# A change to a kernel

A Trainium2 kernel in raw Bass. Each change is traced through the code before it is run; then its result is given, and at the end why.

## The inputs

From the reference program:

~~~python
kernel_name = 'mk_prb_d1_jaxref_r8_6be1d0'
_drawn_inputs = setup_inputs
def setup_inputs(seed: int=0):
    np.random.seed(seed)
    _w = jnp.asarray
    def _L0_attn_setup():
        import jax, jax.numpy as jnp
        import numpy as np
        import math
        HIDDEN = 128
        HEADS = 16
        HEAD_DIM = HIDDEN // HEADS
        B, S = (2, 256)
        def _xavier(key, shape):
            fan_in, fan_out = (shape[1], shape[0])
            limit = math.sqrt(6.0 / (fan_in + fan_out))
            return jax.random.uniform(key, shape, jnp.float32, -limit, limit)
        key = jax.random.key(seed)
        ks = jax.random.split(key, 5)
        x = jax.random.normal(ks[0], (B, S, HIDDEN), jnp.float32)
        Wq = _xavier(ks[1], (HIDDEN, HIDDEN))
        Wk = _xavier(ks[2], (HIDDEN, HIDDEN))
        Wv = _xavier(ks[3], (HIDDEN, HIDDEN))
        Wo = _xavier(ks[4], (HIDDEN, HIDDEN))
        bq = jnp.zeros((HIDDEN,), jnp.float32)
        bk = jnp.zeros((HIDDEN,), jnp.float32)
        bv = jnp.zeros((HIDDEN,), jnp.float32)
        bo = jnp.zeros((HIDDEN,), jnp.float32)
        return {'x': x, 'Wq': Wq, 'bq': bq, 'Wk': Wk, 'bk': bk, 'Wv': Wv, 'bv': bv, 'Wo': Wo, 'bo': bo}
    _L0_attn_in = _L0_attn_setup()
    def _L0_ffn_setup():
        import jax, jax.numpy as jnp
        import numpy as np
        key = jax.random.key(seed)
        k1, k2, k3 = jax.random.split(key, 3)
        B, T, D, E = (4, 256, 128, 8)
        x = jax.random.normal(k1, (B, T, D), dtype=jnp.float32)
        gate_w = jax.random.normal(k2, (E, D), dtype=jnp.float32) * (1.0 / np.sqrt(D))
        bound = float(np.sqrt(6.0 / (D + D)))
        We = jax.random.uniform(k3, (E, D, D), dtype=jnp.float32, minval=-bound, maxval=bound)
        return {'x': x, 'gate_w': gate_w, 'We': We}
    _L0_ffn_in = _L0_ffn_setup()
    _d = {'L0_attn_x': _L0_attn_in['x'], 'L0_attn_Wq': _L0_attn_in['Wq'], 'L0_attn_bq': _L0_attn_in['bq'], 'L0_attn_Wk': _L0_attn_in['Wk'], 'L0_attn_bk': _L0_attn_in['bk'], 'L0_attn_Wv': _L0_attn_in['Wv'], 'L0_attn_bv': _L0_attn_in['bv'], 'L0_attn_Wo': _L0_attn_in['Wo'], 'L0_attn_bo': _L0_attn_in['bo'], 'L0_ffn_gate_w': _L0_ffn_in['gate_w'], 'L0_ffn_We': _L0_ffn_in['We']}
    _x0 = _d['L0_attn_x']
    _d['L0_attn_x'] = jax.random.normal(jax.random.fold_in(jax.random.key(seed), 1), (32, 256, 128), dtype=_x0.dtype)
    del _x0
    return _d
def setup_inputs(seed=0):
    import zlib
    import numpy as np
    out = dict(_drawn_inputs(seed))
    spreads = {'L0_attn_bq': (0.0, 0.582),
     'L0_attn_bk': (0.0, 0.8),
     'L0_attn_bv': (0.0, 0.1),
     'L0_attn_bo': (0.0, 0.1)}
    factors = {}
    for name, (base, spread) in spreads.items():
        noise = np.random.default_rng([zlib.crc32(name.encode()), seed]).standard_normal(out[name].shape)
        drawn = base * np.exp(spread * noise) if base else spread * noise
        out[name] = jnp.asarray(drawn.astype(out[name].dtype))
    for name, factor in factors.items():
        out[name] = (out[name] * factor).astype(out[name].dtype)
    return out
~~~

## The kernel

This version passes the check below. Parts that the changes do not touch are left out, as marked.

~~~python
from contextlib import ExitStack
import concourse.bass as bass
from concourse import mybir
FP32 = mybir.dt.float32
BF16 = mybir.dt.bfloat16
FP32R = mybir.dt.float32r
U32 = mybir.dt.uint32
ALU = mybir.AluOpType
ACT = mybir.ActivationFunctionType
AX = mybir.AxisListType
NSEQ, S, D = 32, 256, 128
H, HD = 16, 8
# ... lines 13 to 19 stand in the diff
ZERO_ROWS = HD
MASK_ROW = MAX_ROW + ZERO_ROWS
STEPS = 3
MASK_ROWS = -(-P // STEPS)
ALL_ROWS = MASK_ROW + MASK_ROWS
HALF = P // 2
HG = 4
NG = H // HG
ITEMS = 3 * NG
LAG = 4
VW = 32
VGRP = 3
OW = HD + 1
VG = D + E
EH = 4
# ... lines 35 to 44 left out
class Seq:
# ... lines 46 to 50 left out
    def n(self):
        return self.i * NB + self.c
    @property
    def buf(self):
        return self.c % NB
    @property
    def turn(self):
        return self.i + self.c // NB
# ... lines 59 to 61 left out
def upto(seq, per=1, k=None, unit=1):
    return 0 if seq.none else (seq.n * per + (per if k is None else k)) * unit
def bass_block(nc, x, wq, wk, bq, bk, wv, bv, wo, bo, gate, we, out):
    ctx = ExitStack()
    with ctx:
        def sb(name, shape, dt=FP32):
            return ctx.enter_context(nc.sbuf_tensor(name, shape, dt))
        def sbs(name, shape, dt=FP32, n=NB):
# ... lines 70 to 74 left out
        def sems(*names):
            return [sem(n) for n in names]
# ... lines 77 to 97 left out
        xnT_hl = sbs("xnT_hl", [P, 2, S], FP32R)
# ... lines 99 to 109 left out
        xnT_high = sb("xnT_high", [P, S])
# ... lines 111 to 132 left out
        res = sb("res", [P, QT, D])
        oT = sb("oT", [P, 2, S])
        rden = sb("rden", [P, QT, H])
        o_sb = sb("o_sb", [P, QT, D])
        oTn = sb("oTn", [P, S])
        score_ps = [pb(f"score_ps{b}") for b in range(2)]
        scoreT_ps = [pb(f"scoreT_ps{b}") for b in range(2)]
        oT_ps = pb("oT_ps")
        m0, m1, m2 = pb("m0"), pb("m1"), pb("m2")
        moe_ps = [m1, m2]
        scratch = [nc.dram_tensor(f"scratch{b}", [3 * PARTS, P, S], BF16, kind="Internal").ap() for b in range(NB)]
        ld_qk, ld_w, ld_we, ld_bias, pool_const, dve_const, pe_bias, dve_bias = sems(
            "ld_qk", "ld_w", "ld_we", "ld_bias", "pool_const", "dve_const", "pe_bias", "dve_bias")
        act_stack, dve_stack, dve_fill, dve_zero, dve_weights, act_weights = sems(
            "act_stack", "dve_stack", "dve_fill", "dve_zero", "dve_weights", "act_weights")
        pool_steps, ld_zero = sems("pool_steps", "ld_zero")
        dma_x = sems(*(f"dma_x{b}" for b in range(NB)))
        dma_scratch_q, dma_scratch_k = sems("dma_scratch_q", "dma_scratch_k")
        dma_stack, dma_max, dma_out = sems("dma_stack", "dma_max", "dma_out")
        dve_stats, dve_mv, pool_eps, pool_rstd, dve_xn = sems("dve_stats", "dve_mv", "pool_eps", "pool_rstd", "dve_xn")
        pe_xnT, act_xnT, dve_halves, act_high, pool_xb = sems("pe_xnT", "act_xnT", "dve_halves", "act_high", "pool_xb")
        pe_qk, act_part1, dve_rest, act_part2, pool_part3 = sems("pe_qk", "act_part1", "dve_rest", "act_part2", "pool_part3")
        pe_score, dve_max, dve_mpart, pe_mT, act_mT = sems("pe_score", "dve_max", "dve_mpart", "pe_mT", "act_mT")
        pe_vg, act_v, dve_gap, act_gate, dve_gate = sems(
            "pe_vg", "act_v", "dve_gap", "act_gate", "dve_gate")
        pe_scoreT, act_exp, pe_pv, act_oT = sems("pe_scoreT", "act_exp", "pe_pv", "act_oT")
        pe_moe, dve_lower, act_upper, pool_sum = sems("pe_moe", "dve_lower", "act_upper", "pool_sum")
        pe_o, dve_den, dve_o, pe_oTn, act_oTn, pe_y, dve_out = sems(
            "pe_o", "dve_den", "dve_o", "pe_oTn", "act_oTn", "pe_y", "dve_out")
# ... lines 162 to 173 stand in the diff
            with eng_fori(0, LOOPS) as i:
                for u in range(NB):
                    slot(Seq(i, LOOP0 + u), LOOP0 + u)
            for s in range(LOOP0 + NB * LOOPS, NSEQ + 2):
                slot(Seq(0, s), s)
        def has(s, k):
            return 0 <= s + k < NSEQ
        def behind(t, s, n):
            k = -1 if n >= LAG else -2
            return (t + k, (n - LAG) % ITEMS) if has(s, k) else (None, None)
        block = ctx.enter_context(nc.Block())
        @block.sync
        def _(sp):
            sp.dma_start(x_sb[0][:], x_t[0]).then_inc(dma_x[0], 16)
            sp.dma_start(wqk_sb[:, 0, :], wq).then_inc(ld_qk, 16)
            sp.dma_start(wqk_sb[:, 1, :], wk).then_inc(ld_qk, 16)
            sp.dma_start(bqk_sb[:, 0:1], bq.unsqueeze(1)).then_inc(ld_qk, 16)
            sp.dma_start(bqk_sb[:, 1:2], bk.unsqueeze(1)).then_inc(ld_qk, 16)
            sp.dma_start(wvg_sb[:, 0:D], wv).then_inc(ld_w, 16)
            sp.dma_start(wvg_sb[:, D:VG], gate).then_inc(ld_w, 16)
            sp.dma_start(wo_sb[:], wo).then_inc(ld_w, 16)
            sp.dma_start(bv_sb[:], bv.unsqueeze(1)).then_inc(ld_w, 16)
            sp.dma_start(bias_out[:], bo.unsqueeze(0).to_broadcast([P, D])).then_inc(ld_bias, 16)
            sp.wait_ge(pool_const, 1)
            for b in range(NB):
                sp.dma_start(scratch[b][PARTS], zeros[:]).then_inc(ld_zero, 16)
            def store(fin):
                sp.wait_ge(dve_out, upto(fin))
                sp.dma_start(out_t[fin.n], out_sb[:]).then_inc(dma_out, 16)
# ... lines 203 to 221 stand in the diff
                    sp.dma_start(scr[2 * PARTS + 1:].rearrange("a r t -> r a t"), parts[:, 1, 0:PARTS - 1]).then_inc(dma_scratch_k, 16)
                    sp.wait_ge(pool_part3, upto(pre, per=2, k=1))
                    sp.dma_start(scr[0:PARTS].rearrange("a r t -> r a t"), parts[:, 0]).then_inc(dma_scratch_q, 16)
                    sp.wait_ge(pool_part3, upto(pre, per=2))
                    sp.dma_start(scr[PARTS + 1:2 * PARTS + 1].rearrange("a r t -> r a t"), parts[:, 1]).then_inc(dma_scratch_k, 16)
# ... lines 227 to 235 stand in the diff
                    sp.wait_ge(dma_scratch_q, upto(pre, unit=16))
                    for r in range(PARTS):
                        n = PART_ROWS + (ZERO_ROWS if r == PARTS - 1 else 0)
                        sp.dma_start(qs[r * PART_ROWS:r * PART_ROWS + n], rows[0:n]).then_inc(dma_stack, 16)
                    sp.wait_ge(dma_scratch_k, upto(pre, per=2, unit=16))
                    for r in range(PARTS):
                        turned = PART_ROWS + ZERO_ROWS + r * HD
                        sp.dma_start(ks[r * PART_ROWS:(r + 1) * PART_ROWS],
                                     rows[turned:turned + PART_ROWS]).then_inc(dma_stack, 16)
            over_slots(sp.Fori, slot)
            store(Seq(0, NSEQ - 1))
            sp.wait_ge(dma_out, upto(Seq(0, NSEQ - 1), unit=16))
        @block.gpsimd
        def _(pool):
            g = nc.gpsimd
            g.memset(zeros[:], 0.0).then_inc(pool_const, 1)
            g.memset(minus_half[:], -0.5).then_inc(pool_const, 1)
            g.memset(ident[:], 0.0).then_inc(pool_const, 1)
            g.memset(ident_b[:], 0.0).then_inc(pool_const, 1)
            g.memset(q_steps[:], 0.0).then_inc(pool_const, 1)
            g.memset(k_steps[:], 0.0).then_inc(pool_const, 1)
            g.iota(expert_no[:], pattern=[[1, E]], base=0, channel_multiplier=0,
                   allow_small_or_imprecise_dtypes=True).then_inc(pool_const, 1)
            pool.wait_ge(pool_const, CONSTS)
            for i in range(STEPS):
                g.affine_select(out=k_steps[:], in_=k_steps[:], compare_op=ALU.is_gt, fill=B_STEPS[i],
                                base=1 + i - STEPS * MASK_ROW, pattern=[[-1, P]], channel_multiplier=STEPS).then_inc(pool_steps, 1)
# ... lines 263 to 266 left out
            g.affine_select(out=k_steps[:], in_=k_steps[:], compare_op=ALU.is_ge, fill=1.0,
                            base=-MASK_ROW, pattern=[[0, P]], channel_multiplier=1).then_inc(pool_steps, 1)
            for m in (ident, ident_b):
                g.affine_select(out=m[:], in_=m[:], compare_op=ALU.not_equal, fill=1.0, base=0,
                                pattern=[[-1, P]], channel_multiplier=1).then_inc(pool_const, 1)
            def part3(pre, c):
                pool.wait_ge(act_part2, upto(pre, per=2, k=c + 1))
                pool.wait_ge(dma_scratch_q, upto(pre + (-1), unit=16))
                pool.wait_ge(dma_scratch_k, upto(pre + (-1), per=2, unit=16))
                g.tensor_tensor(parts[:, c, 2, :], rest[:, c, :], parts[:, c, 1, :], ALU.subtract).then_inc(pool_part3, 1)
            def sum_tile(m, q):
                pool.wait_ge(dve_lower, upto(m, per=2, k=q + 1))
                pool.wait_ge(act_upper, upto(m, per=2, k=q + 1))
                g.tensor_tensor(fours[:, :, q, :], lower[:, :, q, :], upper[:, :, q, :], ALU.add).then_inc(pool_sum, 1)
            def slot(t, s):
# ... lines 282 to 290 stand in the diff
                        g.tensor_tensor(pairs[:], fours[:, 0:2], fours[:, 2:4], ALU.add).then_inc(pool_sum, 1)
                    if n == 6 and has(s, -2):
# ... lines 293 to 300 stand in the diff
                        g.tensor_scalar(var_eps[:], mv[:, :, 1], 1.0, EPS, ALU.mult, ALU.add).then_inc(pool_eps, 1)
                        pool.wait_ge(pool_eps, upto(nxt))
                        g.tensor_tensor(rstd[:], var_eps[:], minus_half[:], ALU.pow).then_inc(pool_rstd, 1)
                    if n == 8 and has(s, -2):
                        m = t + (-2)
                        pool.wait_ge(pool_sum, upto(m, per=RESULT, k=FOURS))
                        pool.wait_ge(pool_xb, upto(m))
                        pool.wait_ge(dve_out, upto(m + (-1)))
                        g.tensor_tensor(res[:], mixed[:], xb[m.buf][:], ALU.add).then_inc(pool_sum, 1)
                    if n == 9 and has(s, 0):
                        pool.wait_ge(dma_x[t.buf], 16 * (t.turn + 1))
                        if s == 0:
                            pool.wait_ge(dve_bias, 1)
                        g.tensor_tensor(xb[t.buf][:], x_sb[t.buf][:],
# ... lines 315 to 319 left out
        def _(act):
# ... lines 321 to 337 left out
            def take_values(t, s):
                act.wait_ge(pe_vg, upto(t))
                act.wait_ge(dve_gate, upto(t + (-1), per=WEIGHT, k=INDEX))
                a.copy(logits[:], m1[:, 0:QT * VG].rearrange("p (q c) -> p q c", q=QT)[:, :, D:VG])
                act.wait_ge(pe_pv, upto(t + (-NB), per=NG))
                if s < NB:
                    act.wait_ge(dve_fill, 1 + s)
                for q in range(QT):
                    v = vaug[t.buf][:, q].rearrange("p h c -> p (h c)")
# ... lines 347 to 350 left out
                    a.copy(dst, src[:, 0:n3 * HD].rearrange("p (j c d) -> p j c d", j=VGRP, d=HD))
                    ins = a.copy(vaug[t.buf][:, q, n3:H, 0:HD], src[:, n3 * HD:D].rearrange("p (c d) -> p c d", d=HD))
                ins.then_inc(act_v, 1)
            def part1(pre):
                act.wait_ge(pe_qk, upto(pre))
                act.wait_ge(dma_scratch_q, upto(pre + (-1), unit=16))
                act.wait_ge(dma_scratch_k, upto(pre + (-1), per=2, unit=16))
                for c in range(2):
                    ins = a.activation(parts[:, c, 0, :], m2[:, c * S:(c + 1) * S], ACT.Identity, bias=bqk_sb[:, c:c + 1])
                ins.then_inc(act_part1, 1)
            def part2(pre, c):
                act.wait_ge(dve_rest, upto(pre, per=2, k=c + 1))
                a.copy(parts[:, c, 1, :], rest[:, c, :]).then_inc(act_part2, 1)
            def upper_experts(m, q):
                act.wait_ge(pe_moe, upto(m, per=4, k=2 * q + 2))
                act.wait_ge(dve_gate, upto(m, per=WEIGHT))
                act.wait_ge(pool_sum, upto(m + (-1), per=RESULT, k=q + 1))
                for e in range(EH):
                    ins = a.activation(upper[:, e, q, :], m2[:, e * D:(e + 1) * D], ACT.Copy,
                                       scale=weight[m.buf][:, q, EH + e:EH + e + 1])
                ins.then_inc(act_upper, 1)
            def slot(t, s):
                for n in range(ITEMS):
                    if n == 1 and has(s, -1):
                        m = t + (-1)
# ... lines 376 to 391 stand in the diff
                    if n == 11 and has(s, -1):
                        upper_experts(t + (-1), 1)
# ... lines 394 to 401 stand in the diff
                        act.wait_ge(pe_o, upto(fin + (-1)))
                        a.copy(oT[:].rearrange("p r t -> p (r t)"), oT_ps[:]).then_inc(act_oT, 1)
                    if n == 5 and has(s, 0):
                        act.wait_ge(dve_gap, upto(t))
                        a.activation(egap[:], gap[:], ACT.Exp).then_inc(act_gate, 1)
                    if n == 10 and has(s, -2):
                        fin = t + (-2)
                        act.wait_ge(pe_oTn, upto(fin))
                        act.wait_ge(pe_y, upto(fin + (-1)))
                        a.copy(oTn[:], m0[:, 0:S]).then_inc(act_oTn, 1)
                    if n == 6 and has(s, -1):
                        upper_experts(t + (-1), 0)
            def fill_keys(b):
# ... lines 415 to 425 stand in the diff
            a.activation(table_load[:], minus_half[:], ACT.Exp)
            act.wait_ge(ld_qk, 16 * NQK)
            act.wait_ge(dve_weights, 1)
            a.copy(wqk_hl[:, 0], w_high[:, 0:2]).then_inc(act_weights, 1)
            over_slots(act.Fori, slot, between)
        @block.vector
        def _(dve):
            v = nc.vector
            n3 = VGRP * HG
            def take_max(t, n):
                dve.wait_ge(pe_score, upto(t, per=ITEMS, k=n + 1))
                grp, j = n // 3, n % 3
                if j == 0:
                    o, w = negmax[t.buf][:, 0, HG * grp:HG * grp + HG], HG
                else:
                    h0 = HG * grp + 2 * (j - 1)
                    o, w = negmax[t.buf][:, 1, h0:h0 + 2], 2
                v.tensor_reduce(o, score_ps[n % 2][:].rearrange("p (h k) -> p h k", h=w),
                                axis=AX.X, op=ALU.max, negate=True).then_inc(dve_max, 1)
            def gates(t, k):
# ... lines 446 to 474 left out
                if k == WEIGHT:
                    dve.wait_ge(dve_gate, upto(t, per=WEIGHT, k=SHARE))
                    dve.wait_ge(pe_moe, upto(t + (-NB), per=4))
                    ins = v.tensor_tensor(weight[t.buf][:], share[:, :, 0], share[:, :, 1], ALU.add)
                ins.then_inc(dve_gate, 1)
            def lower_experts(m, q):
                dve.wait_ge(pe_moe, upto(m, per=4, k=2 * q + 1))
                dve.wait_ge(dve_gate, upto(m, per=WEIGHT))
                dve.wait_ge(pool_sum, upto(m + (-1), per=RESULT, k=q + 1))
                v.tensor_tensor(lower[:, :, q, :], m1[:].rearrange("p (e m) -> p e m", e=EH),
                                weight[m.buf][:, q, 0:EH].unsqueeze(2).to_broadcast([P, EH, D]),
                                ALU.mult).then_inc(dve_lower, 1)
            def max_parts(t, k):
                if k == 0:
                    dve.wait_ge(dve_max, upto(t, per=ITEMS))
                    dve.wait_ge(pe_mT, upto(t + (-1)))
                    ins = v.tensor_copy(mparts[:, :, 0, :], negmax[t.buf][:])
                else:
                    dve.wait_ge(dve_mpart, upto(t, per=4, k=k))
                if k == 1:
                    ins = v.tensor_tensor(mrest[:], negmax[t.buf][:], mparts[:, :, 0, :], ALU.subtract)
# ... lines 496 to 505 left out
            def low_half(full, high, low):
                return v.tensor_tensor(low, full, high, ALU.subtract)
            def halve_input(nxt, k):
                if k == 0:
                    dve.wait_ge(act_xnT, upto(nxt))
                    dve.wait_ge(act_high, upto(nxt + (-1)))
                    high_half(xnT[nxt.buf][:], xnT_high[:]).then_inc(dve_halves, 1)
                else:
                    dve.wait_ge(dve_halves, upto(nxt, per=2, k=1))
                    dve.wait_ge(pe_moe, upto(nxt + (-NB), per=4))
                    low_half(xnT[nxt.buf][:], xnT_high[:], xnT_hl[nxt.buf][:, 1]).then_inc(dve_halves, 1)
            def slot(t, s):
                fin = t + (-2)
                for n in range(ITEMS):
                    if has(s, 0):
# ... lines 521 to 528 stand in the diff
                            v.scalar_tensor_tensor(rest[:, c, :], m2[:, c * S:(c + 1) * S], bqk_sb[:, c:c + 1],
                                                   parts[:, c, 0, :], ALU.add, ALU.subtract).then_inc(dve_rest, 1)
                    if n == 4 and has(s, 0):
                        gates(t, INDEX)
                    if n == 5 and has(s, 0):
                        gates(t, FLOAT)
                    if n == 5 and has(s, -1):
                        lower_experts(t + (-1), 0)
# ... lines 537 to 557 stand in the diff
                        low_half(wqk_sb[:], w_high[:, 0:2], wqk_hl[:, 1]).then_inc(dve_weights, 1)
                    if n == 7 and has(s, 0):
                        gates(t, FIRST)
                    if n == 8 and has(s, 0):
                        gates(t, SECOND)
                    if n == 8 and has(s, -2):
                        dve.wait_ge(pe_o, upto(fin))
                        for q in range(QT):
                            first, last = outputs(q)
                            v.reciprocal(rden[:, q, 0:n3].rearrange("p (j c) -> p j c", c=HG), first[:, :, :, HD])
                            ins = v.reciprocal(rden[:, q, n3:H], last[:, :, HD])
                        ins.then_inc(dve_den, 1)
                    if n == 9 and has(s, -2):
                        dve.wait_ge(dve_den, upto(fin))
                        dve.wait_ge(pe_oTn, upto(fin + (-1)))
                        for q in range(QT):
                            first, last = outputs(q)
                            rd = rden[:, q, :].unsqueeze(2).to_broadcast([P, H, HD])
                            v.tensor_tensor(o_sb[:, q, 0:n3 * HD].rearrange("p (j c d) -> p j c d", j=VGRP, d=HD),
                                            first[:, :, :, 0:HD],
                                            rd[:, 0:n3, :].rearrange("p (j c) d -> p j c d", c=HG), ALU.mult)
# ... lines 579 to 586 stand in the diff
                            ins = v.tensor_scalar(xn[:, q, :], x_sb[nxt.buf][:, q, :], mv[:, q, 0:1], rstd[:, q:q + 1],
                                                  ALU.subtract, ALU.mult)
                        ins.then_inc(dve_xn, 1)
                    if n == 9 and has(s, -1):
                        lower_experts(t + (-1), 1)
                    if n == 10 and has(s, 0):
                        gates(t, SHARE)
                if has(s, 0):
# ... lines 595 to 606 stand in the diff
                    dve.wait_ge(pe_y, upto(fin))
                    dve.wait_ge(pool_sum, upto(fin, per=RESULT))
                    dve.wait_ge(dma_out, upto(fin + (-1), unit=16))
                    v.tensor_tensor(out_sb[:].rearrange("p q d -> p (q d)"), m0[:, 0:S],
                                    res[:].rearrange("p q d -> p (q d)"), ALU.add).then_inc(dve_out, 1)
            def fill_vaug(b):
                v.memset(vaug[b][:], 0.0).then_inc(dve_zero, 1)
                dve.wait_ge(dve_zero, 2 + b)
                for q in range(QT):
                    vv = vaug[b][:, q].rearrange("p h c -> p (h c)")
                    v.memset(bass.AP(tensor=vv.tensor, offset=vv.offset + HD,
                                     ap=[list(vv.ap[0]), [HG * VW + OW, VGRP], [VW, HG]]), 1.0)
                    ins = v.memset(vaug[b][:, q, n3:H, HD], 1.0)
                ins.then_inc(dve_fill, 1)
            def fill_queries(b):
# ... lines 622 to 631 stand in the diff
                    v.tensor_scalar(bv_wide[:], bv_wide[:], bv_sb[:], None, ALU.add).then_inc(dve_const, 1)
                    fill_vaug(0)
                    dve.wait_ge(pe_bias, 1)
                    dve.wait_ge(ld_bias, 16)
# ... lines 636 to 642 stand in the diff
                    dve.wait_ge(dve_weights, 3)
                    low_half(we_sb[:], w_high[:], we_hl[:, 1]).then_inc(dve_weights, 1)
            v.memset(bv_wide[:], 0.0).then_inc(dve_zero, 1)
            over_slots(dve.Fori, slot, between)
        @block.tensor
        def _(pe):
            tn = nc.tensor
            def by_halves(o, high, low, other_high, other_low):
                for first, l, r in ((True, high, other_high), (False, high, other_low), (False, low, other_high)):
                    ins = tn.matmul(o, l, r, start=first, stop=l is low)
                return ins
            def score_item(t, n):
                grp, j = n // 3, n % 3
                if n >= 2:
                    pe.wait_ge(dve_max, upto(t, per=ITEMS, k=n - 1))
                else:
                    pe.wait_ge(dve_max, upto(t + (-1), per=ITEMS, k=ITEMS + n - 1))
                if n == 0:
                    pe.wait_ge(dma_stack, upto(t, unit=16 * NSTACK))
                ps = score_ps[n % 2][:]
                qs, ks = qstack[t.buf], kstack[t.buf]
                if j == 0:
                    for c in range(HG):
                        h = HG * grp + c
                        ins = tn.matmul(ps[:, c * P:(c + 1) * P], qs[0:ALL_ROWS, h, 0:P], ks[0:ALL_ROWS, h, 0:P],
                                        start=True, stop=True)
                else:
                    for c in range(2):
                        h = HG * grp + 2 * (j - 1) + c
                        for q, top in ((0, MAX_ROW), (1, ALL_ROWS)):
                            ins = tn.matmul(ps[:, c * S + q * P:c * S + (q + 1) * P], qs[0:top, h, P:S],
                                            ks[0:top, h, q * P:(q + 1) * P], start=True, stop=True)
                ins.then_inc(pe_score, 1)
            def scoreT_item(f, n):
                grp, j = n // 3, n % 3
                if n >= 2:
                    pe.wait_ge(act_exp, upto(f, per=ITEMS, k=n - 1))
                else:
                    pe.wait_ge(act_exp, upto(f + (-1), per=ITEMS, k=ITEMS + n - 1))
                if n == 0:
                    pe.wait_ge(dma_max, upto(f, unit=16))
                ps = scoreT_ps[n % 2][:]
                qs, ks = qstack[f.buf], kstack[f.buf]
                if j < 2:
                    for c in range(2):
                        h = HG * grp + 2 * j + c
                        for q, top in ((0, ALL_ROWS), (1, MAX_ROW + PARTS)):
                            ins = tn.matmul(ps[:, c * S + q * P:c * S + (q + 1) * P], ks[0:top, h, 0:P],
                                            qs[0:top, h, q * P:(q + 1) * P], start=True, stop=True)
                else:
                    for c in range(HG):
                        h = HG * grp + c
                        ins = tn.matmul(ps[:, c * P:(c + 1) * P], ks[0:ALL_ROWS, h, P:S], qs[0:ALL_ROWS, h, P:S],
                                        start=True, stop=True)
                ins.then_inc(pe_scoreT, 1)
            def values(f, grp):
# ... lines 699 to 702 left out
                pr, va = probs[grp % 2], vaug[f.buf]
                c0 = S if grp == NG - 1 else 0
                for q in range(QT):
                    for c in range(HG):
                        h = HG * grp + c
                        quad = slice(32 * c, 32 * c + 32)
                        o = oT_ps[quad, c0:c0 + S] if q == 0 else oT_ps[quad, c0 + P:c0 + S]
                        i = pr[:, 0:3:2, c, :] if q == 0 else pr[:, 1, c, :]
                        ins = tn.matmul(o, va[:, q, h, :], i, start=q == 0 and grp in (0, NG - 1),
                                        stop=q == 1 and grp in (NG - 2, NG - 1), skip_group_check=True)
                ins.then_inc(pe_pv, 1)
            def experts(m, s, d):
                q, up = d // 2, d % 2
                if d == 0:
                    if has(s, 0):
                        pe.wait_ge(act_v, upto(m + 1))
# ... lines 719 to 726 stand in the diff
                    pe.wait_ge(dve_lower, upto(m, per=2, k=1))
                if d == 3:
                    pe.wait_ge(act_upper, upto(m, per=2, k=1))
                if s == 1 and d == 0:
                    pe.wait_ge(dve_weights, 4)
                    pe.wait_ge(act_weights, 2)
                cols = slice(q * P, (q + 1) * P)
                by_halves(moe_ps[up][:], xnT_hl[m.buf][:, 0, cols], xnT_hl[m.buf][:, 1, cols],
# ... lines 735 to 749 stand in the diff
                            pe.wait_ge(act_v, upto(t))
                        for q in range(QT):
# ... lines 752 to 758 stand in the diff
                        for q in range(QT):
                            ins = tn.matmul(m1[:, q * VG:(q + 1) * VG], xnT[t.buf][:, q * P:(q + 1) * P], wvg_sb[:],
                                            start=True, stop=True)
                        ins.then_inc(pe_vg, 1)
                    if n == 1 and has(s, -1):
                        pe.wait_ge(dve_mpart, upto(mix, per=4))
                        if s == 1:
                            pe.wait_ge(dve_bias, 1)
                        pe.wait_ge(dve_out, upto(fin + (-1)))
                        stand_alone(pe, pe_passed)
                        mTp = m0[:].bitcast(BF16)
                        for q in range(QT):
                            ins = tn.transpose(mTp[0:PARTS * H, q * P:(q + 1) * P],
                                               mparts[:, q].rearrange("p a h -> p (a h)"), ident_b[:])
                        ins.then_inc(pe_mT, 1)
                    if n == 3 and has(s, -2):
                        values(fin, NG - 2)
                    if n in (9, 11) and has(s, -1):
                        values(mix, (n - 9) // 2)
                    if n in EXPERT_STEPS and has(s, -1):
                        experts(mix, s, EXPERT_STEPS.index(n))
                    if n == 10 and has(s, -2):
                        pe.wait_ge(dve_o, upto(fin))
                        for q in range(QT):
                            ins = tn.transpose(m0[:, q * P:(q + 1) * P], o_sb[:, q, :], ident[:])
                        ins.then_inc(pe_oTn, 1)
                    if f and has(s, 0):
# ... lines 786 to 796 stand in the diff
                            ins = by_halves(m2[:, c * S:(c + 1) * S], wqk_hl[:, 0, c], wqk_hl[:, 1, c],
                                            xnT_hl[pre.buf][:, 0], xnT_hl[pre.buf][:, 1])
                        ins.then_inc(pe_qk, 1)
                    if n == 7 and has(s, -2):
                        pe.wait_ge(act_oT, upto(fin))
                        if has(s, -1):
                            pe.wait_ge(act_mT, upto(mix))
                        else:
                            pe.wait_ge(dve_out, upto(fin + (-1)))
                        for q in range(QT):
                            for r in range(2):
                                c = (q * 2 + r) * P
                                ins = tn.transpose(m0[:, c:c + P], oT[:, r, q * P:(q + 1) * P], ident[:])
                        ins.then_inc(pe_o, 1)
                    if n == 11 and has(s, -2):
                        pe.wait_ge(act_oTn, upto(fin))
# ... lines 813 to 848 left out
~~~

## The check

Each version is built for the chip and then run in the instruction-level simulator with its race detector on. The run must end, and the outputs must be finite and agree with the reference within bounds. A version can fail by a data race, a semaphore race, a deadlock, NaN or inf, wrong values, a read of memory that it has not written, or a refusal by the build. The simulator fills memory that was never written with NaN and refuses most reads of bytes that still belong to an earlier tile.

## Change 1, to the kernel above

~~~diff
--- before.py
+++ after.py
@@ -13,7 +13,8 @@
 E = 8
 P = 128
 QT = S // P
-NB = 3
+NB = 4
+PRE, NXT = 2, 3
 PARTS = 3
 PART_ROWS = PARTS * HD
 MAX_ROW = PARTS * PART_ROWS
@@ -162,12 +163,12 @@
         dve_passed, pe_passed, sp_passed, pool_passed = sems("dve_passed", "pe_passed", "sp_passed", "pool_passed")
         NSTACK = 6
         NQK, NW, CONSTS = 4, 4, 7
-        LOOP0 = 3
+        LOOP0 = 4
         LOOPS = (NSEQ - 2 - LOOP0) // NB
         x_t = x.rearrange("(s q p) d -> s p q d", q=QT, p=P)
         out_t = out.rearrange("(s q p) d -> s p q d", q=QT, p=P)
         def over_slots(eng_fori, slot, between=None):
-            for s in range(-2, LOOP0):
+            for s in range(-NXT, LOOP0):
                 slot(Seq(0, s), s)
                 if between:
                     between(s)
@@ -203,19 +204,19 @@
             def slot(t, s):
                 if has(s, -3):
                     store(t + (-3))
-                if has(s, 2) and s > -2:
-                    nxt = t + 2
+                if has(s, NXT) and s > -NXT:
+                    nxt = t + NXT
                     sp.wait_ge(dve_xn, upto(nxt + (-NB)))
                     sp.wait_ge(pool_xb, upto(nxt + (-NB)))
                     sp.dma_start(x_sb[nxt.buf][:], x_t[nxt.n]).then_inc(dma_x[nxt.buf], 16)
-                if s == -1:
+                if s == -2:
                     sp.dma_start(we_sb[:], we.rearrange("e d m -> d e m")).then_inc(ld_we, 16)
                 if has(s, -1):
                     m = t + (-1)
                     sp.wait_ge(act_mT, upto(m))
                     sp.dma_start(qstack[m.buf][MAX_ROW:MAX_ROW + PARTS], mT[:]).then_inc(dma_max, 16)
-                if has(s, 1):
-                    pre, last = t + 1, t + (1 - NB)
+                if has(s, PRE):
+                    pre, last = t + PRE, t + (PRE - NB)
                     scr = scratch[pre.buf]
                     sp.wait_ge(act_part1, upto(pre))
                     sp.wait_ge(act_part2, upto(pre, per=2))
@@ -227,9 +228,9 @@
                     sp.wait_ge(pe_scoreT, upto(last, per=ITEMS))
                     sp.wait_ge(pe_score, upto(last, per=ITEMS))
                     stand_alone(sp, sp_passed)
-                    if s < 2:
-                        sp.wait_ge(dve_stack, s + 2)
-                        sp.wait_ge(act_stack, s + 2)
+                    if s < NB - PRE:
+                        sp.wait_ge(dve_stack, s + PRE + 1)
+                        sp.wait_ge(act_stack, s + PRE + 1)
                         sp.wait_ge(ld_zero, 16 * NB)
                     rows = scr.rearrange("a (d h) t -> (a d) (h t)", h=H)
                     qs, ks = (st[pre.buf][:].rearrange("p h t -> p (h t)") for st in (qstack, kstack))
@@ -282,9 +283,9 @@
                 for n in range(ITEMS):
                     if n == (1 if has(s, -1) else 3) and has(s, -2):
                         sum_tile(t + (-2), 1)
-                    if n == 3 and has(s, 1):
-                        part3(t + 1, 0)
-                        part3(t + 1, 1)
+                    if n == 3 and has(s, PRE):
+                        part3(t + PRE, 0)
+                        part3(t + PRE, 1)
                     if n == 4 and has(s, -2):
                         m = t + (-2)
                         pool.wait_ge(pool_sum, upto(m, per=RESULT, k=SUM_Q1))
@@ -293,8 +294,8 @@
                         m = t + (-2)
                         pool.wait_ge(pool_sum, upto(m, per=RESULT, k=PAIRS))
                         g.tensor_tensor(mixed[:], pairs[:, 0], pairs[:, 1], ALU.add).then_inc(pool_sum, 1)
-                    if n == 7 and has(s, 2):
-                        nxt = t + 2
+                    if n == 7 and has(s, NXT):
+                        nxt = t + NXT
                         pool.wait_ge(dve_mv, upto(nxt))
                         pool.wait_ge(dve_xn, upto(nxt + (-1)))
                         stand_alone(pool, pool_passed)
@@ -376,16 +377,17 @@
                         act.wait_ge(pe_mT, upto(m))
                         act.wait_ge(dma_max, upto(m + (-1), unit=16))
                         a.copy(mT[:], m0[:].bitcast(BF16)[0:PARTS * H, 0:S]).then_inc(act_mT, 1)
-                    if n == 1 and has(s, 1):
-                        part1(t + 1)
-                    if n == 0 and has(s, 1):
-                        act.wait_ge(dve_halves, upto(t + 1, per=2, k=1))
-                        act.wait_ge(pe_moe, upto(t + (1 - NB), per=4))
-                        a.copy(xnT_hl[(t + 1).buf][:, 0], xnT_high[:]).then_inc(act_high, 1)
+                    if n == 1 and has(s, PRE):
+                        part1(t + PRE)
+                    if n == 0 and has(s, PRE):
+                        pre = t + PRE
+                        act.wait_ge(dve_halves, upto(pre, per=2, k=1))
+                        act.wait_ge(pe_moe, upto(pre + (-NB), per=4))
+                        a.copy(xnT_hl[pre.buf][:, 0], xnT_high[:]).then_inc(act_high, 1)
                     if n == 0 and has(s, 0):
                         take_values(t, s)
-                    if n == 11 and has(s, 2):
-                        nxt = t + 2
+                    if n == 11 and has(s, NXT):
+                        nxt = t + NXT
                         act.wait_ge(pe_xnT, upto(nxt))
                         act.wait_ge(pe_moe, upto(nxt + (-NB), per=4))
                         a.copy(xnT[nxt.buf][:], m1[:, 0:S]).then_inc(act_xnT, 1)
@@ -394,8 +396,8 @@
                     f, k = behind(t, s, n)
                     if f:
                         take_exp(f, k)
-                    if n in (2, 3) and has(s, 1):
-                        part2(t + 1, n - 2)
+                    if n in (2, 3) and has(s, PRE):
+                        part2(t + PRE, n - 2)
                     if n == 5 and has(s, -2):
                         fin = t + (-2)
                         act.wait_ge(pe_pv, upto(fin, per=NG))
@@ -415,11 +417,11 @@
                 a.copy(kstack[b][HALF:P].rearrange("p h (q t) -> p (h q) t", q=QT),
                        k_steps[HALF:P].unsqueeze(1).to_broadcast([HALF, H * QT, P])).then_inc(act_stack, 1)
             def between(s):
-                if s < NB - 2:
-                    if s == -2:
+                if s < NB - NXT:
+                    if s == -NXT:
                         act.wait_ge(pool_steps, 2 * STEPS + 1)
-                    fill_keys(s + 2)
-                if s == 0:
+                    fill_keys(s + NXT)
+                if s == -1:
                     act.wait_ge(dve_weights, 3)
                     a.copy(we_hl[:, 0], w_high[:]).then_inc(act_weights, 1)
             act.wait_ge(pool_const, 2)
@@ -521,8 +523,8 @@
                         take_max(t, n)
                     if n == 1 and has(s, 0):
                         gates(t, TOP)
-                    if n == 2 and has(s, 1):
-                        pre = t + 1
+                    if n == 2 and has(s, PRE):
+                        pre = t + PRE
                         dve.wait_ge(act_part1, upto(pre))
                         dve.wait_ge(pool_part3, upto(pre + (-1), per=2))
                         for c in range(2):
@@ -537,21 +539,21 @@
                     if n == 6 and has(s, 0):
                         gates(t, HIT)
                         gates(t, TOTAL)
-                    if n == 6 and has(s, 2):
-                        nxt = t + 2
+                    if n == 6 and has(s, NXT):
+                        nxt = t + NXT
                         dve.wait_ge(dma_x[nxt.buf], 16 * (nxt.turn + 1))
                         for q in range(QT):
                             ins = v.bn_stats(stats[:, q, :], x_sb[nxt.buf][:, q, :])
                         ins.then_inc(dve_stats, 1)
-                    if n == 7 and has(s, 2):
-                        nxt = t + 2
+                    if n == 7 and has(s, NXT):
+                        nxt = t + NXT
                         dve.wait_ge(dve_stats, upto(nxt))
                         dve.wait_ge(pool_eps, upto(nxt + (-1)))
                         stand_alone(dve, dve_passed)
                         for q in range(QT):
                             ins = v.bn_aggr(mv[:, q, :], stats[:, q, :])
                         ins.then_inc(dve_mv, 1)
-                    if n == 7 and s == -2:
+                    if n == 7 and s == -NXT:
                         dve.wait_ge(ld_qk, 16 * NQK)
                         high_half(wqk_sb[:], w_high[:, 0:2]).then_inc(dve_weights, 1)
                         dve.wait_ge(dve_weights, 1)
@@ -579,8 +581,8 @@
                             ins = v.tensor_tensor(o_sb[:, q, n3 * HD:D].rearrange("p (c d) -> p c d", d=HD),
                                                   last[:, :, 0:HD], rd[:, n3:H, :], ALU.mult)
                         ins.then_inc(dve_o, 1)
-                    if n == 9 and has(s, 2):
-                        nxt = t + 2
+                    if n == 9 and has(s, NXT):
+                        nxt = t + NXT
                         dve.wait_ge(pool_rstd, upto(nxt))
                         dve.wait_ge(pe_xnT, upto(nxt + (-1)))
                         for q in range(QT):
@@ -595,12 +597,12 @@
                     max_parts(t, 0)
                     gates(t, WEIGHT)
                     max_parts(t, 1)
-                if has(s, 2):
-                    halve_input(t + 2, 0)
+                if has(s, NXT):
+                    halve_input(t + NXT, 0)
                 if has(s, 0):
                     max_parts(t, 2)
-                if has(s, 2):
-                    halve_input(t + 2, 1)
+                if has(s, NXT):
+                    halve_input(t + NXT, 1)
                 if has(s, 0):
                     max_parts(t, 3)
                 if has(s, -2):
@@ -622,10 +624,10 @@
                 v.tensor_copy(qstack[b][HALF:P].rearrange("p h (q t) -> p (h q) t", q=QT),
                               q_steps[HALF:P].unsqueeze(1).to_broadcast([HALF, H * QT, P])).then_inc(dve_stack, 1)
             def between(s):
-                if s < NB - 2:
-                    if s == -2:
+                if s < NB - NXT:
+                    if s == -NXT:
                         dve.wait_ge(pool_steps, 2 * STEPS)
-                    fill_queries(s + 2)
+                    fill_queries(s + NXT)
                 if s == -1:
                     dve.wait_ge(ld_w, 16 * NW)
                     dve.wait_ge(dve_zero, 1)
@@ -636,7 +638,7 @@
                     v.tensor_tensor(bias_out[:], bias_out[:], m0[:, 0:D], ALU.add).then_inc(dve_bias, 1)
                 if 0 <= s < NB - 1:
                     fill_vaug(s + 1)
-                if s == 0:
+                if s == -1:
                     dve.wait_ge(ld_we, 16)
                     dve.wait_ge(act_weights, 1)
                     high_half(we_sb[:], w_high[:]).then_inc(dve_weights, 1)
@@ -719,8 +721,8 @@
                     else:
                         pe.wait_ge(dve_lower, upto(m + (-1), per=2))
                 if d == 1:
-                    if has(s, 1):
-                        pe.wait_ge(dve_rest, upto(m + 2, per=2))
+                    if has(s, PRE):
+                        pe.wait_ge(dve_rest, upto(m + (1 + PRE), per=2))
                     else:
                         pe.wait_ge(act_upper, upto(m + (-1), per=2))
                 if d == 2:
@@ -735,15 +737,15 @@
                           *(we_hl[:, a, EH * up:EH * (up + 1), :].rearrange("p e m -> p (e m)") for a in range(2))
                           ).then_inc(pe_moe, 1)
             def slot(t, s):
-                pre, mix, fin = t + 1, t + (-1), t + (-2)
+                pre, mix, fin = t + PRE, t + (-1), t + (-2)
                 for n in range(ITEMS):
                     f, k = behind(t, s, n)
                     if has(s, 0):
                         score_item(t, n)
                     elif f:
                         scoreT_item(f, k)
-                    if n == 11 and has(s, 2):
-                        pe.wait_ge(dve_xn, upto(t + 2))
+                    if n == 11 and has(s, NXT):
+                        pe.wait_ge(dve_xn, upto(t + NXT))
                         if has(s, -1):
                             pe.wait_ge(dve_lower, upto(mix, per=2))
                         elif has(s, 0):
@@ -752,7 +754,7 @@
                             ins = tn.transpose(m1[:, q * P:(q + 1) * P], xn[:, q, :], ident[:])
                         ins.then_inc(pe_xnT, 1)
                     if n == 0 and has(s, 0):
-                        if has(s, 1):
+                        if has(s, PRE):
                             pe.wait_ge(act_xnT, upto(pre))
                         else:
                             pe.wait_ge(dve_lower, upto(fin, per=2))
@@ -786,11 +788,11 @@
                         scoreT_item(f, k)
                     if n == 5 and has(s, -2):
                         values(fin, NG - 1)
-                    if n == 1 and has(s, 1):
+                    if n == 1 and has(s, PRE):
                         pe.wait_ge(act_upper, upto(fin, per=2))
                         pe.wait_ge(dve_halves, upto(pre, per=2))
                         pe.wait_ge(act_high, upto(pre))
-                        if s == -1:
+                        if s == -PRE:
                             pe.wait_ge(dve_weights, 2)
                             pe.wait_ge(act_weights, 1)
                         for c in range(2):
~~~

### Trace

1. Hunks in order.
- Constants: `NB` 3→4, `PRE, NXT = 2, 3`. Every `sbs` buffer with the default `n=NB`, `scratch` and `dma_x` goes to four.
- `LOOP0` 3→4, and `over_slots` starts at -3.
- SP: x load at `t + NXT`, `we` load at s = -2, scratch and stack DMAs for `t + PRE` with `last = t + (PRE - NB)`, and new start thresholds on `dve_stack` and `act_stack`.
- Pool: `part3` at PRE, statistics at NXT.
- ACT: `part1`, `part2`, `act_high` at PRE; `xnT` at NXT; `fill_keys(s + NXT)`; `we_hl` copy in between(-1).
- DVE: `rest` at PRE; statistics, `xn`, halves at NXT; `fill_queries(s + NXT)`; `we` halves in between(-1).
- PE: `pre = t + PRE`, transposes of NXT into `m1`, `dve_rest` wait at `m + (1 + PRE)`, weights gate at s = -PRE.

2. Loop arithmetic. `LOOPS = (32 - 2 - 4) // 4 = 6`, so the loop covers slots 4 to 27 and the tail 28 to 33. Inside the loop `has` sees s = 4..7, so k from -3 to 3 is true; at the real slot 27, NXT gives 30, below 32. The tail has slot 28 load 31 and slot 29 load none. `s < NB` conditions only hold in the unrolled prologue -3..3. The trip counts agree.

3. Buffer reuse distances. The x load waits `dve_xn` and `pool_xb` at nxt-NB = s+3-4 = s-1, formerly s+2-3 = s-1. `act_high` waits `pe_moe` at s-2, formerly s-2. `xnT` and the low half wait `pe_moe` at s-1 both ways. `last` is s-2 both ways. Each of these keeps its slot offset, because NB and both prefetch distances grew by one. `dma_x[0]` takes x 0, 4, 8 with thresholds `16 * (turn + 1)`, one load per semaphore at a time.

4. Does `m1` stay ordered at the start? Slot -3 transposes sequence 0, slot -2 sequence 1. Between them PE runs the slot -2, n=1 projection, which waits `dve_halves` for 0, and DVE reached that after `dve.wait_ge(act_xnT, upto(nxt))`. At slot 0 `pe.wait_ge(act_xnT, upto(pre))` names sequence 2, which slot -1 transposed. At slot 30 the else branch waits `dve_lower` for 28, and slot 29 transposed nothing. Those waits protect `m1`.

5. Does `m2` stay ordered before experts exist? At slot -1, `qk` for 1 overwrites the `qk` of 0. PE waits `act_high` for 1, which ACT issues after slot -2's `part2`, and both of those waited `dve_rest`; `rest` in turn waited `act_part1`. From slot 1, expert d=1 waits `dve_rest` for m+3 = s+2, exactly the `qk` issued in that slot.

6. Weights. Slot -3 gives `dve_weights` 1 then 2; PE's first `qk` at s = -2 waits 2 and `act_weights` 1. Between(-1) overwrites `w_high` after `act.wait`-side copying is shown by `act_weights` 1, reaching 3 and 4; `we` was requested in SP slot -2. PE waits for 4 and 2 at s = 1. The bias matmul that raises `pe_bias` is in lines left out, and its consumer stays at s = -1.

7. Initial fills. `fill_queries` and `fill_keys` run for s = -3..0, giving buffers 0..3. SP asks for s+3 = 1, 2, 3, 4 at s = -2..1. `fill_vaug` covers 0 at s = -1, then 1..3 at s = 0..2, and ACT's `dve_fill` wait runs to 4 at s = 3. `ld_zero` wants 64, and four zero DMAs are issued. All four buffers are initialized by these lines.

8. `scratch` reuse: stores for pre overwrite what stack(s-2) read. `act_part1` for pre follows PE's slot s projection, and PE's earlier slot s-2 had waited `dma_stack` for s-2 at n=0. That chain depends on the `dma_stack` wait really meaning that those DMAs have landed, which needs its own check.

9. Can the wait `pe.wait_ge(dma_stack, upto(t, unit=16 * NSTACK))` be met by other DMAs than those of t? Each sequence issues six DMAs with `.then_inc(dma_stack, 16)`, 96 in all, on one semaphore for every buffer.
- Before: stack(s+1) was issued in SP slot s, behind `act_part1` for s+1, which needs PE's projection at slot s, n=1. PE had by then passed its slot s, n=0 wait for stack(s). Only one sequence was in flight at a wait.
- After: SP slot -2 issues stack(0) and SP slot -1 issues stack(1). PE first waits, for 96, at slot 0, n=0.

10. Does any wait between those two batches imply stack(0) has landed? In SP slot -1 the waits are `dve_xn` and `pool_xb` for the x load (zero), `act_part1`, `act_part2`, `pool_part3` for 1, then `pe_scoreT` and `pe_score` at last = -3 (zero), `dve_stack` and `act_stack` at 2, `ld_zero`, `dma_scratch_q` and `dma_scratch_k` for 1. Of the producers of those, PE's slot -1 `qk`, ACT, DVE and Pool, ACT's `part1` and Pool's `part3` wait on `dma_scratch` for 0, and none waits on `dma_stack`. Scratch(0) landing only lets stack(0) start. `stand_alone` has its body left out; its call carries only `sp_passed`.
So up to twelve DMAs can be adding to `dma_stack` when PE waits for 96.

11. Does issue on the same SP queue order them? The Trainium skill's DMA page says completion is not FIFO per issuing engine, and that with two DMAs in flight on one semaphore a wait can pass before the first has fully landed. Increments from stack(1) can make up the 96 while rows of `qstack[0]` or `kstack[0]` are still being written.

12. A middle trip, slot 10: stack(10) came from SP slot 8, stack(11) from SP slot 9 after `pe_scoreT` for 7, that is PE slot 9, n=3. PE waits 96·11 = 1056 at slot 10, n=0. No wait on 1056 precedes stack(11), so the ambiguity recurs every trip. At slot 31 no stack(32) exists, and the total 3072 is unambiguous.

13. Other DMA semaphores: `dma_scratch_q` and `dma_scratch_k` are serialized by `part1` waiting for pre-1; `dma_out` by DVE's wait for fin-1; `dma_max` by ACT's wait for m-1. Only `dma_stack` lost its single-flight property.

14. No cycle appears: SP slot s needs PE slot s through n=3, and PE needs stacks from SP slot s-2. The forecast is a semaphore race on `dma_stack`, structurally present from the first wait at slot 0; the read of partly written `qstack`/`kstack` follows from the same cause and ranks after it. Operand legality and value arithmetic are unchanged.

Verdict before the run: it fails with a semaphore race (chance of passing: 9 in 100).

### Result

The version failed with a semaphore race.

~~~text
SemaphoreRace: PE (I-3884) waits for semaphore $122 dma_stack >= 96, which can be met by SP (I-85) (incremented it to 16), SP (I-86) (incremented it to 32), SP (I-87) (incremented it to 48), SP (I-89) (incremented it to 64), SP (I-90) (incremented it to 80), SP (I-91) (incremented it to 96) and also by SP (I-109) (incremented it to 112), SP (I-110) (incremented it to 128), SP (I-111) (incremented it to 144), SP (I-113) (incremented it to 160), SP (I-114) (incremented it to 176), SP (I-115) (incremented it to 192): on hardware the wait may pass after either.
~~~

## Trying a fix

Steps 9 to 12 found this fault. I-85 to I-91 are the six DMAs of sequence 0, bringing `dma_stack` to the 96 that PE (I-3884) wants; I-109 to I-115 are those of sequence 1, reaching 192. Each buffer needs its own count.

~~~diff
--- before.py
+++ after.py
@@ -150,5 +150,6 @@
         dma_x = sems(*(f"dma_x{b}" for b in range(NB)))
         dma_scratch_q, dma_scratch_k = sems("dma_scratch_q", "dma_scratch_k")
-        dma_stack, dma_max, dma_out = sems("dma_stack", "dma_max", "dma_out")
+        dma_stack = sems(*(f"dma_stack{b}" for b in range(NB)))
+        dma_max, dma_out = sems("dma_max", "dma_out")
         dve_stats, dve_mv, pool_eps, pool_rstd, dve_xn = sems("dve_stats", "dve_mv", "pool_eps", "pool_rstd", "dve_xn")
         pe_xnT, act_xnT, dve_halves, act_high, pool_xb = sems("pe_xnT", "act_xnT", "dve_halves", "act_high", "pool_xb")
@@ -238,10 +239,10 @@
                     for r in range(PARTS):
                         n = PART_ROWS + (ZERO_ROWS if r == PARTS - 1 else 0)
-                        sp.dma_start(qs[r * PART_ROWS:r * PART_ROWS + n], rows[0:n]).then_inc(dma_stack, 16)
+                        sp.dma_start(qs[r * PART_ROWS:r * PART_ROWS + n], rows[0:n]).then_inc(dma_stack[pre.buf], 16)
                     sp.wait_ge(dma_scratch_k, upto(pre, per=2, unit=16))
                     for r in range(PARTS):
                         turned = PART_ROWS + ZERO_ROWS + r * HD
                         sp.dma_start(ks[r * PART_ROWS:(r + 1) * PART_ROWS],
-                                     rows[turned:turned + PART_ROWS]).then_inc(dma_stack, 16)
+                                     rows[turned:turned + PART_ROWS]).then_inc(dma_stack[pre.buf], 16)
             over_slots(sp.Fori, slot)
             store(Seq(0, NSEQ - 1))
@@ -661,5 +662,5 @@
                     pe.wait_ge(dve_max, upto(t + (-1), per=ITEMS, k=ITEMS + n - 1))
                 if n == 0:
-                    pe.wait_ge(dma_stack, upto(t, unit=16 * NSTACK))
+                    pe.wait_ge(dma_stack[t.buf], 16 * NSTACK * (t.turn + 1))
                 ps = score_ps[n % 2][:]
                 qs, ks = qstack[t.buf], kstack[t.buf]
~~~

Sequences t and t+1 now count on different semaphores. The next batch on the same one, t+4, is issued after SP waits `pe_score` for t, whose matmuls follow PE's wait, so its increments are ordered after that wait. The threshold is 96 per turn, the form `dma_x` already uses. Three more semaphores are needed. Remaining risk: a left-out use of `dma_stack`, or a later fault that the stop at the first wait hid; the other reuse distances recount cleanly. Chance of passing: 87 in 100.

The patched version passed the check.

The pass confirms that no race or deadlock remains in the simulator; it was not run on a chip. The patch cures the fault, keeps `NB` 4 and the deeper prefetch, and adds no wait; it costs three semaphores. "Each buffer needs its own count" is too strong: stack(t+2) needs PE's projection in slot t, after its wait for stack(t), so two alternating semaphores would do. A wait in SP for the full count of the batch before, placed ahead of the first DMA of each new batch, would also order the increments, at the price of keeping one batch in flight.

## Why change 1 failed

The deciding rule is from the Trainium skill's DMA page: completion is not FIFO per issuing engine, and two DMAs in flight on one semaphore can satisfy a wait before the first has landed. The page reports stale data measured on trn2 that way, so a chip can read half-written `qstack`/`kstack`. Before the change, stack(s+1) was issued only behind PE's projection in slot s, hence after its wait for stack(s).

The trace in hindsight. The deciding steps hold: 9 set one sequence in flight against two, 10 searched the waits between the batches, and 11 supplied the rule. Step 10 left `stand_alone` open because its body is left out; the message settles that it does not order the two batches. Step 6 left the `pe_bias` producer to unseen lines. The patched version, which changes only `dma_stack`, bears out steps 13 and 14 in the simulator: no other race and no deadlock was reported there.

To carry over. When a deeper prefetch issues a DMA batch a stage earlier, recount for every DMA semaphore how many batches can be in flight at each wait. Correctly rotated buffers do not help if a later batch raises the same counter while its increments are ordered neither after the wait nor after the increments that the wait counts. One counter may serve all buffers where one of those orders holds, as it did before the change.
